# A change to a kernel

A Trainium2 kernel in raw Bass. Each change is traced through the code before it is run; then its result is given, and at the end why.

## The inputs

From the reference program:

~~~python
kernel_name = 'mk_xattn_seq_d4_seqx_r4_c09a52'
~~~

The reference program's inputs, by name, type and shape:

~~~text
x: float32 [8, 112, 256]
ctx_1024: float32 [8, 375, 256]
mask_Bx1xSxS2_ff0: float32 [8, 1, 112, 375]
L0_xattn_sa_ln_g: float32 [256]
L0_xattn_sa_ln_b: float32 [256]
L0_xattn_sa_in_w: float32 [768, 256]
L0_xattn_sa_in_b: float32 [768]
L0_xattn_sa_out_w: float32 [256, 256]
L0_xattn_sa_out_b: float32 [256]
L0_xattn_ca_q_ln_g: float32 [256]
L0_xattn_ca_q_ln_b: float32 [256]
L0_xattn_ca_kv_ln_g: float32 [256]
L0_xattn_ca_kv_ln_b: float32 [256]
L0_xattn_ca_in_w: float32 [768, 256]
L0_xattn_ca_in_b: float32 [768]
L0_xattn_ca_out_w: float32 [256, 256]
L0_xattn_ca_out_b: float32 [256]
L0_xattn_moe_ln_g: float32 [256]
L0_xattn_moe_ln_b: float32 [256]
L0_xattn_router_w: float32 [8, 256]
L0_xattn_router_b: float32 [8]
L0_xattn_e_fc1_w: float32 [8, 1024, 256]
L0_xattn_e_fc1_b: float32 [8, 1024]
L0_xattn_e_fc2_w: float32 [8, 256, 1024]
L0_xattn_e_fc2_b: float32 [8, 256]
L1_xattn_ln1a_g: float32 [256]
L1_xattn_ln1a_b: float32 [256]
L1_xattn_ln1b_g: float32 [256]
L1_xattn_ln1b_b: float32 [256]
L1_xattn_ln2a_g: float32 [256]
L1_xattn_ln2a_b: float32 [256]
L1_xattn_ln2b_g: float32 [256]
L1_xattn_ln2b_b: float32 [256]
L1_xattn_sa_qw: float32 [256, 256]
L1_xattn_sa_qb: float32 [256]
L1_xattn_sa_kw: float32 [256, 256]
L1_xattn_sa_kb: float32 [256]
L1_xattn_sa_vw: float32 [256, 256]
L1_xattn_sa_vb: float32 [256]
L1_xattn_sa_pw: float32 [256, 256]
L1_xattn_sa_pb: float32 [256]
L1_xattn_ca_qw: float32 [256, 256]
L1_xattn_ca_qb: float32 [256]
L1_xattn_ca_kw: float32 [256, 256]
L1_xattn_ca_kb: float32 [256]
L1_xattn_ca_vw: float32 [256, 256]
L1_xattn_ca_vb: float32 [256]
L1_xattn_ca_pw: float32 [256, 256]
L1_xattn_ca_pb: float32 [256]
L1_xattn_m1_w1: float32 [256, 1024]
L1_xattn_m1_b1: float32 [1024]
L1_xattn_m1_w2: float32 [1024, 256]
L1_xattn_m1_b2: float32 [256]
L1_xattn_m2_w1: float32 [256, 1024]
L1_xattn_m2_b1: float32 [1024]
L1_xattn_m2_w2: float32 [1024, 256]
L1_xattn_m2_b2: float32 [256]
L2_xattn_s1: float32 [256]
L2_xattn_wq_c: float32 [256, 16, 64]
L2_xattn_wk_c: float32 [256, 4, 64]
L2_xattn_wv_c: float32 [256, 4, 64]
L2_xattn_wo_c: float32 [1024, 256]
L2_xattn_s2: float32 [256]
L2_xattn_w1_1: float32 [256, 2048]
L2_xattn_w2_1: float32 [1024, 256]
L2_xattn_s3: float32 [256]
L2_xattn_wq_s: float32 [256, 16, 64]
L2_xattn_wk_s: float32 [256, 4, 64]
L2_xattn_wv_s: float32 [256, 4, 64]
L2_xattn_wo_s: float32 [1024, 256]
L2_xattn_s4: float32 [256]
L2_xattn_w1_2: float32 [256, 2048]
L2_xattn_w2_2: float32 [1024, 256]
L3_xattn_ln1_w: float32 [256]
L3_xattn_ln2_w: float32 [256]
L3_xattn_Wq: float32 [256, 1024]
L3_xattn_Wk: float32 [256, 256]
L3_xattn_Wv: float32 [256, 256]
L3_xattn_Wo: float32 [1024, 256]
L3_xattn_Wgate: float32 [256, 1024]
L3_xattn_Wup: float32 [256, 1024]
L3_xattn_Wdown: float32 [1024, 256]
~~~

## The kernel

This version passes the check below. Parts that the changes do not touch are left out, as marked.

~~~python
from contextlib import ExitStack
import numpy as np
import concourse.bass as bass
from concourse import mybir
F32 = mybir.dt.float32
I32 = mybir.dt.int32
ALU = mybir.AluOpType
ACT = mybir.ActivationFunctionType
AX_X = mybir.AxisListType.X
P = 128
B, S, D = 8, 112, 256
T = 375
KC, KP = 3, 125
H, HG = 16, 4
DC = D // P
E, FF = 8, 1024
FC = FF // P
HALF = B // 2 * S
NEG = -1.0e30
class Attn:
    def __init__(self, name, dh, cross, kind, eps, norm_ctx=False, mask=None, qk=None, qkv_bias=False, out_bias=None,
                 reads_ctx=False):
        self.name, self.dh, self.cross, self.kind, self.eps = name, dh, cross, kind, eps
        self.norm_ctx, self.mask, self.qk, self.qkv_bias, self.out_bias = norm_ctx, mask, qk, qkv_bias, out_bias
        self.reads_ctx = reads_ctx
        self.nk = T if cross else S
# ... lines 27 to 35 stand in the diff
        self.nprobs = 4
# ... lines 37 to 42 stand in the diff
            self.dve = {0: ["norm"], 2: ["cnorm"]} if norm_ctx else {0: ["norm"]}
        elif dh == 16:
            self.plan = {1: ["XT"], 2: ["Q", "K0"], 3: ["V0"]}
            self.dve = {0: ["norm"], 1: ["stats"]} if reads_ctx else {0: ["norm"]}
        elif cross:
# ... lines 48 to 54 stand in the diff
                self.dve = {0: ["norm"], 2: ["cnorm"],
# ... lines 56 to 63 stand in the diff
    def in_bank(self, bank, before=None):
        end = len(self.pieces) if before is None else self.pieces.index(before)
        return sum(self.bank_of[x] == bank for x in self.pieces[:end])
class Mlp:
    def __init__(self, name, kind, eps, act, out_bias=None, experts=1):
        self.name, self.kind, self.eps, self.act, self.out_bias, self.experts = name, kind, eps, act, out_bias, experts
BLOCKS = [
# ... lines 71 to 73 left out
    Attn("L1_sa", 16, False, "ln", 1e-6, mask="causal", qkv_bias=True, out_bias=2),
# ... lines 75 to 77 left out
    Attn("L2_ca", 64, True, "rms", 1e-6, qk="norm"),
    Mlp("L2_m1", "rms", 1e-6, "swiglu"),
    Attn("L2_sa", 64, False, "rms", 1e-6, qk="norm"),
    Mlp("L2_m2", "rms", 1e-6, "swiglu"),
    Attn("L3_ca", 64, True, "rms", 1e-6, norm_ctx=True, mask="input", qk="rope"),
# ... lines 83 to 86 left out
    def __init__(self, i, o):
        self.i, self.o = i, o
    def __add__(self, k):
        return Batch(self.i, self.o + k)
def parity(m):
    return (m if isinstance(m, int) else m.o) % 2
# ... lines 93 to 110 stand in the diff
            at["qk"] += B * bool(blk.qk)
            at["ctx"] += B // 2 * (blk.cross or blk.reads_ctx)
            at["mask"] += B // 2 * (blk.mask == "input")
            at["wat"] += 1
        else:
            at["xn"] += 1
            at["out"] += B * (1 if blk.experts == 1 else blk.experts + 1)
            at["ff"] += blk.experts * 2 * FC
            at["hh"] += 4
            at["wml"] += 1
# ... lines 121 to 123 left out
def columns():
    at, n = {}, 0
    def put(name, width):
        nonlocal n
        at[name] = n
        n += width
    for blk in BLOCKS:
# ... lines 131 to 133 left out
        if isinstance(blk, Attn):
# ... lines 135 to 159 left out
def build(nc, x, ctx, mask, consts, rows, b2, rbias, attn_w, mlp_w, out):
    with ExitStack() as es:
        def sb(name, shape, dt=F32):
            return es.enter_context(nc.sbuf_tensor(name, shape, dt))
        def sem(name):
            return es.enter_context(nc.semaphore(name))
# ... lines 166 to 172 left out
        xn = sb("xn", [S, D])
        wat = sb("wat", [P, 5 * FF])
        wml = sb("wml", [P, 8 * FF + 2 * FC])
# ... lines 176 to 186 left out
        sizes = dict(qz=2 * H * S, kT=2 * DC * T, pT=4 * KC * HG * S, probs=6 * 448, ms=2 * 448, oT=8 * S,
                     cn=KC * D, hT=DC * S, cT=DC * T, qt=FF, kt=KC * D, sq=FF)
        arena = sb("arena", [P, sum(sizes.values())])
        view, a0 = {}, 0
# ... lines 191 to 193 left out
        qz = view["qz"].rearrange("p (t h s) -> p t h s", t=2, h=H)
        kT = view["kT"].rearrange("p (t c k) -> p t c k", t=2, c=DC)
        pT = view["pT"].rearrange("p (t k h s) -> p t k h s", t=4, k=KC, h=HG)
        probs = view["probs"].rearrange("p (t k) -> p t k", t=6)
        ms = view["ms"].rearrange("p (t k) -> p t k", t=2)
        oT = view["oT"].rearrange("p (c s) -> p c s", s=S)
        cn = view["cn"].rearrange("p (k d) -> p k d", k=KC)
        hT = view["hT"].rearrange("p (c s) -> p c s", c=DC)
        cT = view["cT"].rearrange("p (c k) -> p c k", c=DC)
        qt, sq = view["qt"], view["sq"]
        kt = view["kt"].rearrange("p (k d) -> p k d", k=KC)
# ... lines 205 to 217 left out
        big1 = gsc[:, 256:768].rearrange("p (b i j) -> p b i j", b=B, i=E)
        gcur = gsc[:, 224:240].rearrange("p (t b) -> p t b", t=2)
        gT = arena[0:E, g1 + 4 * HALF + 1024:g1 + 4 * HALF + 1024 + B * S]
        big2 = sb("big2", [S, 512])[:, :].rearrange("p (b i j) -> p b i j", b=B, i=E)
        gates = sb("gates", [S, E, B])
        rstd8 = sb("rstd8", [S, B])
# ... lines 224 to 231 stand in the diff
        wat_loaded = [sem("wat_loaded0"), sem("wat_loaded1")]
        wml_loaded = [sem("wml_loaded0"), sem("wml_loaded1")]
        ctx_loaded = [sem("ctx_loaded0"), sem("ctx_loaded1")]
        mask_loaded = [sem("mask_loaded0"), sem("mask_loaded1")]
# ... lines 236 to 242 stand in the diff
        qk_ready = sem("qk_ready")
        kr_ready = sem("kr_ready")
        rope_step = sem("rope_step")
        scored, masked, maxed = sem("scored"), sem("masked"), sem("maxed")
# ... lines 247 to 252 stand in the diff
        h_full, h_done = sem("h_full"), sem("h_done")
        gate_full, gate_exp, gate_ready = sem("gate_full"), sem("gate_exp"), sem("gate_ready")
        gt_full, gt_done = sem("gt_full"), sem("gt_done")
        block = es.enter_context(nc.Block())
        PREV_CROSS = {}
        last = None
        for n, blk in enumerate(BLOCKS):
            if isinstance(blk, Attn) and blk.cross:
                PREV_CROSS[n] = last
                last = n
        ATTN = [n for n, blk in enumerate(BLOCKS) if isinstance(blk, Attn)]
        MLPS = [n for n, blk in enumerate(BLOCKS) if isinstance(blk, Mlp)]
        def wat_at(n):
            return (5 * FF // 2) * (ATTN.index(n) % 2) if BLOCKS[n].dh == 16 else 0
        def attn_weights(n):
            blk, o = BLOCKS[n], wat_at(n)
            dq = blk.cq * P
            wq = wat[:, o:o + DC * dq].rearrange("p (k n) -> p k n", k=DC)
            o += DC * dq
            wk = wat[:, o:o + DC * D].rearrange("p (k n) -> p k n", k=DC)
            o += DC * D
            wv = wat[:, o:o + DC * D].rearrange("p (k n) -> p k n", k=DC)
            o += DC * D
            wo = wat[:, o:o + blk.cq * D].rearrange("p (k n) -> p k n", k=blk.cq)
# ... lines 277 to 280 left out
        def mlp_weights(n, half=None):
# ... lines 282 to 284 left out
            w1 = wml[:, o:o + DC * w1n].rearrange("p (k n) -> p k n", k=DC)
            o += DC * w1n
            w2 = wml[:, o:o + FC * D].rearrange("p (f n) -> p f n", f=FC)
# ... lines 288 to 307 left out
        def batches(eng, body):
            body(0)
            with eng.Fori(0, B // 2 - 1) as i:
                body(Batch(i, 1))
                body(Batch(i, 2))
            body(B - 1)
            body(B)
        def count(base, per, b, k=0):
            if isinstance(b, int):
                return b * per + (base + k)
            return b.i * (2 * per) + max(b.o * per + base + k, 1)
        def more(b):
            return not isinstance(b, int) or b < B - 1
        def lagged(b, s, lag, units):
            b, s = (b, s - lag) if s >= lag else (b + -1, s - lag + units)
            return None if isinstance(b, int) and not 0 <= b < B else (b, s)
# ... lines 324 to 333 left out
        def wait(eng, s, value):
            if isinstance(value, int) and value <= 0:
                return
            eng.wait_ge(s, value)
        @block.sync
        def _(sp):
            def load_attn(n):
# ... lines 341 to 345 left out
                sp.dma_start(wat[:, o:o + attn_width(blk)], attn_w[n]).then_inc(wat_loaded[i % 2], 16)
            def load_mlp(n):
# ... lines 348 to 351 left out
                sp.dma_start(wml[:, WH * half:WH * half + mlp_width(blk)], mlp_w[n]).then_inc(wml_loaded[half], 16)
            def load_context(n):
# ... lines 354 to 363 left out
                for m in range(B):
# ... lines 365 to 368 left out
                    elif m >= 2:
                        if blk.norm_ctx:
                            sp.wait_ge(cn_ready, st["cn"] + m - 1)
                        else:
                            sp.wait_ge(w_full, st["w"] + (m - 2) * np_ + blk.pieces.index("CT1") + 1)
                        if blk.mask == "input":
                            sp.wait_ge(masked, st["masked"] + (m - 1) * blk.units)
# ... lines 376 to 379 left out
            sp.dma_start(bias_rows[:, :, :], rows.partition_broadcast(P)).then_inc(loaded, 16)
            sp.dma_start(rb_row[:, :], rbias.partition_broadcast(P)).then_inc(loaded, 16)
# ... lines 382 to 404 left out
        def _(pe):
            def attention(n):
                blk, st = BLOCKS[n], START[n]
                np_, units, gu, lag = len(blk.pieces), blk.units, blk.gu, blk.lag
                wq, wk, wv, wo = attn_weights(n)
                mm = nc.tensor.matmul
                def piece(m, name, outs_before):
# ... lines 412 to 414 left out
                    wait(pe, done, value - 1)
                    if outs_before is not None and blk.bank_of[name] == 0:
                        wait(pe, out_done, outs_before)
# ... lines 418 to 421 left out
                    if name == "XT":
                        pe.wait_ge(xn_ready, count(st["xn"], 1, m, 1))
# ... lines 424 to 426 left out
                    elif name in ("CT0", "CT1"):
                        c = int(name[2])
                        if blk.norm_ctx:
                            pe.wait_ge(cn_ready, count(st["cn"], 1, m, 1))
                        else:
                            pe.wait_ge(ctx_loaded[par], half * 16 + (st["ctx"] * 16 + 16))
# ... lines 433 to 448 left out
                    elif name in ("V0", "V1", "KP0", "KP1"):
# ... lines 450 to 452 left out
                        for i, q in enumerate(chunks):
                            for k2 in range(DC):
                                last = mm(ps[0:blk.kp, W_BANK, i * D:(i + 1) * D], kv[:, k2, q * blk.kp:(q + 1) * blk.kp],
                                          w[:, k2], start=k2 == 0, stop=k2 == DC - 1)
                    elif name in ("QP0", "QP1"):
                        i = int(name[2])
                        for k2 in range(DC):
                            last = mm(ps[0:S, W_BANK, :], hT[:, k2], wq[:, k2, i * 512:(i + 1) * 512],
                                      start=k2 == 0, stop=k2 == DC - 1)
                    elif name in ("QT0", "QT1"):
                        i = int(name[2])
                        if i == 0:
                            pe.wait_ge(qk_ready, count(st["qk"], 1, m, 1))
                        for r in range(4):
                            last = nc.tensor.transpose(ps[:, W_BANK, r * S:(r + 1) * S],
                                                       qt[0:S, (4 * i + r) * P:(4 * i + r + 1) * P], ident[0:S, 0:S])
                    elif name in ("KT0", "KT1"):
                        c = int(name[2])
                        if c == 0:
                            pe.wait_ge(*((kr_ready, count(0, 1, m, 1)) if blk.qk == "rope" else (qk_ready, count(st["qk"], 1, m, 1))))
                        for q in range(blk.kc):
                            last = nc.tensor.transpose(ps[:, W_BANK, q * blk.kp:(q + 1) * blk.kp],
                                                       kt[0:blk.kp, q, c * P:(c + 1) * P], ident[0:blk.kp, 0:blk.kp])
                    last.then_inc(w_full, 1)
                def scores(b, s):
                    free = masked if blk.mask else exped
                    base = st["masked"] if blk.mask else st["unit"]
# ... lines 480 to 485 stand in the diff
                                  qz[:, parity(b), head_of(u) if blk.dh == 16 else u],
# ... lines 487 to 494 stand in the diff
                            o = (i * blk.kc + q) * S
                            last = nc.tensor.transpose(ps[0:blk.kp, T_BANK + s % 2, o:o + S],
                                                       buf[:, i * blk.nk + q * blk.kp:i * blk.nk + (q + 1) * blk.kp],
# ... lines 498 to 504 stand in the diff
                        wait_evacuated(pe, blk, st, b, [x for x in blk.pieces if x[0] == "V"])
                    if g == 3 and blk.no == 2:
                        pe.wait_ge(o_done, count(st["o"], blk.no, b, 1))
                    kp = blk.kp
                    for q in range(blk.kc):
                        if blk.dh == 16:
                            for i in range(HG):
                                c = g // 2
                                last = mm(ps[32 * i:32 * i + 32, O_BANK, c * S:(c + 1) * S], vz16[0:kp, par, q, head_of(g * HG + i)],
                                          pT[0:kp, g % 4, q, i], start=g % 2 == 0 and q == 0,
                                          stop=g % 2 == 1 and q == blk.kc - 1, skip_group_check=True)
                        else:
# ... lines 517 to 522 stand in the diff
                    k = sum(blk.bank_of[x] == 0 for x in blk.early) if more(prep + -1) else 0
                    wait(pe, w_done[0], count(st["w0"], blk.in_bank(0), prep, k))
                    for c in range(blk.cq):
                        last = mm(ps[0:S, W_BANK, 0:D], oT[:, c], wo[:, c], start=c == 0, stop=c == blk.cq - 1)
                    last.then_inc(out_full, 1)
                pe.wait_ge(wat_loaded[st["wat"] % 2], 16 * (st["wat"] // 2 + 1))
                for name in blk.pieces:
                    piece(0, name, None)
                def body(b):
                    for s in steps(b, blk, blk.out_step + 1):
# ... lines 533 to 541 stand in the diff
                            project(b + -1, min(b + 1, B) if isinstance(b, int) else b + 1)
                        if more(b):
                            for name in blk.plan.get(s, []):
                                piece(b + 1, name, count(st["out"], 1, b) if name not in blk.early else None)
                batches(pe, body)
            def feed_forward(n):
                blk, st = BLOCKS[n], START[n]
                mm = nc.tensor.matmul
                glu = blk.act != "gelu"
                pe.wait_ge(xn_ready, st["xn"] + 1)
                for b2_ in range(B // 2):
                    for c in range(DC):
                        for j in range(2):
                            last = nc.tensor.transpose(ps[:, T_BANK + b2_, (c * 2 + j) * S:(c * 2 + j + 1) * S],
                                                       xnA[:, 2 * b2_ + j, c * P:(c + 1) * P], ident[0:S, 0:S])
                    last.then_inc(h_full, 1)
                pe.wait_ge(h_done, st["hh"] + 4)
                if blk.experts > 1:
                    rw = cs("rw", DC * E).rearrange("p (k e) -> p k e", k=DC)
                    for b in range(B):
                        for k2 in range(DC):
                            last = mm(ps[0:S, T_BANK, b * E:(b + 1) * E], hA[:, k2, b * S:(b + 1) * S], rw[:, k2],
# ... lines 564 to 566 left out
                    for b in range(B):
                        last = nc.tensor.transpose(ps[0:E, T_BANK + 1 + b // 4, (b % 4) * S:(b % 4 + 1) * S], gates[:, :, b],
# ... lines 569 to 576 left out
                def expert(base_f, base_o, w1, w2, e_wait):
                    e_wait()
                    nb = 4
                    for half in range(2):
                        for f in range(FC):
# ... lines 582 to 591 left out
                            else:
                                wait(pe, f_done, base_f + (t - 1))
# ... lines 594 to 611 left out
                if blk.experts == 1:
                    w1, w2, _ = mlp_weights(n)
# ... lines 614 to 616 left out
                else:
                    with pe.Fori(0, E // 2) as i:
                        for half in range(2):
                            w1, w2, _ = mlp_weights(n, half)
# ... lines 621 to 624 left out
            for n, blk in enumerate(BLOCKS):
                wait(pe, out_done, START[n]["out"])
                (attention if isinstance(blk, Attn) else feed_forward)(n)
        @block.scalar
        def _(act):
            go = nc.scalar.activation
            def attention(n):
                blk, st = BLOCKS[n], START[n]
                np_, units, lag, nk = len(blk.pieces), blk.units, blk.lag, blk.nk
                kp = blk.kp
                def piece(m, name):
# ... lines 636 to 638 left out
                    act.wait_ge(w_full, count(st["w"], np_, m, k + 1))
# ... lines 640 to 652 left out
                    elif name in ("K0", "K1"):
                        for i, c in enumerate([int(name[1])] if blk.cross else range(DC)):
                            last = go(kT[:, par, c, 0:nk], W[:, i * S:i * S + nk], ACT.Identity,
                                      bias=cs(blk.name + "_bk", DC)[:, c:c + 1])
                    elif name in ("V0", "V1"):
                        chunks = ([0, 1] if name == "V0" else [2]) if blk.cross else [0]
                        for i, q in enumerate(chunks):
                            src = W[0:kp, i * D:(i + 1) * D]
                            if blk.dh == 16:
                                dst = vz[0:kp, par, q * H * 32:(q + 1) * H * 32]
                                dst = bass.AP(tensor=dst.tensor, offset=dst.offset, ap=[list(dst.ap[0]), [64, 8], [48, 2], [1, 16]])
                                last = go(dst, src.rearrange("p (a z d) -> p a z d", z=2, d=16), ACT.Copy)
                            else:
                                last = go(vz64[0:kp, par, q], src, ACT.Copy)
                    elif name in ("QP0", "QP1"):
                        i = int(name[2])
                        last = go(qt[0:S, i * 512:(i + 1) * 512], W[0:S], ACT.Copy)
                    elif name in ("KP0", "KP1"):
                        chunks = ([0, 1] if name == "KP0" else [2]) if blk.cross else [0]
                        last = go(kt[0:kp, chunks[0]:chunks[-1] + 1], W[0:kp, 0:len(chunks) * D].rearrange("p (k d) -> p k d", d=D),
                                  ACT.Copy)
                    elif name in ("QT0", "QT1"):
                        i = int(name[2])
                        for z in range(2):
                            last = go(qz[:, par, 8 * i + 4 * z:8 * i + 4 * z + 4], W[:, 0:4 * S].rearrange("p (r s) -> p r s", s=S),
                                      ACT.Identity, scale=cs("mask64", 2)[:, z:z + 1])
                    elif name in ("KT0", "KT1"):
                        c = int(name[2])
# ... lines 681 to 688 stand in the diff
                        last = go(probs[0:S, s % blk.nprobs, i * nk:(i + 1) * nk], src[:, i * nk:(i + 1) * nk], ACT.Exp,
                                  bias=negmax[:, u:u + 1], accum_out=rowsum[:, u:u + 1])
                    last.then_inc(exped, 1)
                def evacuate(b, o):
                    act.wait_ge(av_done, count(st["group"], 4 // blk.wg, b, 4 if blk.no == 1 else o + 1))
                    if blk.dh == 16:
                        for c in range(DC):
                            last = go(oT[:, c], ps[:, O_BANK, c * S:(c + 1) * S], ACT.Identity,
                                      bias=cs(blk.name + "_bv", DC)[:, c:c + 1])
                    else:
                        last = go(oT[:, 4 * o:4 * o + 4], ps[:, O_BANK, 0:4 * S].rearrange("p (r s) -> p r s", s=S), ACT.Copy)
                    last.then_inc(o_done, 1)
                for name in blk.pieces:
                    piece(0, name)
                def body(b):
                    for s in steps(b, blk, lag + 1):
# ... lines 705 to 711 stand in the diff
                            elif blk.no == 2 and g % 2 == 1:
                                evacuate(at[0], g // 2)
                        if more(b):
                            for name in blk.plan.get(s, []):
                                piece(b + 1, name)
                batches(act, body)
            def feed_forward(n):
                blk, st = BLOCKS[n], START[n]
                for b2_ in range(B // 2):
                    act.wait_ge(h_full, st["hh"] + b2_ + 1)
                    for c in range(DC):
                        bias = cs(blk.name + "_b", DC)[:, c:c + 1] if blk.kind == "ln" else 0.0
                        last = go(hA[:, c, 2 * b2_ * S:(2 * b2_ + 2) * S], ps[:, T_BANK + b2_, c * 2 * S:(c + 1) * 2 * S],
                                  ACT.Identity, bias=bias, scale=cs(blk.name + "_g", DC)[:, c:c + 1])
                    last.then_inc(h_done, 1)
                if blk.experts > 1:
                    act.wait_ge(gate_exp, 1)
                    go(lexp, rank, ACT.Exp).then_inc(gate_exp, 1)
                    act.wait_ge(gt_full, 1)
                    for h in range(2):
                        last = go(gT[:, h * HALF:(h + 1) * HALF], ps[0:E, T_BANK + 1 + h, 0:HALF], ACT.Copy)
                    last.then_inc(gt_done, 1)
                def expert(base_f, base_o, b1):
                    for half in range(2):
                        for f in range(FC):
# ... lines 737 to 739 left out
                            if blk.act == "gelu":
                                if t == 0:
                                    act.wait_ge(out_full, base_o)
                                go(G[:, f, cols], ps[:, t % 4, 0:HALF], ACT.Gelu, bias=b1[:, f:f + 1]).then_inc(f_done, 1)
                            elif blk.act == "silu":
                                if t >= 2:
                                    act.wait_ge(f_done, base_f + (t - 1))
                                go(ta[:, t % 2], ps[:, 2 * (t % 2), 0:HALF], ACT.Silu).then_inc(f_act, 1)
                            else:
                                act.wait_ge(fu_read, base_f2 + (t + 1))
                                go(tb[:, t % 2], ta[:, t % 2], ACT.Sigmoid, scale=1.702).then_inc(f_act, 1)
# ... lines 751 to 763 left out
            for n, blk in enumerate(BLOCKS):
                wait(act, out_done, START[n]["out"])
                (attention if isinstance(blk, Attn) else feed_forward)(n)
        @block.vector
        def _(dve):
# ... lines 769 to 820 left out
            def attention(n):
                blk, st = BLOCKS[n], START[n]
                np_, units, lag, nk, kp = len(blk.pieces), blk.units, blk.lag, blk.nk, blk.kp
                gu = blk.gu
# ... lines 825 to 827 left out
                def extra(name, m, link):
                    par, half = parity(m), pair(m)
                    if name == "stats":
                        dve.wait_ge(ctx_loaded[par], half * 16 + (st["ctx"] * 16 + 16))
# ... lines 832 to 835 left out
                    elif name == "norm":
                        if not isinstance(m, int) or m > 0:
                            dve.wait_ge(w_full, count(st["w"], np_, m, blk.pieces.index("XT") + 1 - np_))
                        one = slice(m, m + 1) if isinstance(m, int) else bass.ds(m.i * 2 + m.o, 1)
                        mean = mv8[0:S, one, 0:1].rearrange("p b o -> p (b o)")
                        normalise(xn[:, :], xs(m), blk.kind, rstd8[:, one], mean).then_inc(xn_ready, 1)
                    elif name == "cnorm":
                        dve.wait_ge(ctx_loaded[par], half * 16 + (st["ctx"] * 16 + 16))
                        if not isinstance(m, int) or m > 0:
                            dve.wait_ge(w_full, count(st["w"], np_, m, blk.pieces.index("CT1") + 1 - np_))
# ... lines 846 to 849 left out
                    elif name == "qsq":
                        dve.wait_ge(*evacuated(blk, st, m, "QP1"))
# ... lines 852 to 869 left out
                    elif name == "ksc":
                        k3 = kt[0:kp, 0:blk.kc].rearrange("p k (h d) -> p (k h) d", d=64)
                        v.tensor_tensor(k3, k3, rstd[0:kp, H:H + 4 * blk.kc].unsqueeze(2).broadcast_to([kp, 4 * blk.kc, 64]),
                                        ALU.mult).then_inc(qk_ready, 1)
                    elif name in ("kr0", "kr1", "kr2", "kr3"):
                        k4 = kt[0:KP].rearrange("p k (h d) -> p k h d", d=64)
                        s4 = sq[0:KP, 0:KC * D].rearrange("p (k h d) -> p k h d", k=KC, d=64)
                        for q in range(KC):
                            cos = cs("cosk", KC * 64, KP)[:, q * 64:(q + 1) * 64].unsqueeze(1)
                            sin = cs("sink", KC * 64, KP)[:, q * 64:(q + 1) * 64].unsqueeze(1)
                            if name == "kr0":
                                if q == 0:
                                    dve.wait_ge(*evacuated(blk, st, m, "KP1"))
# ... lines 883 to 892 left out
                def piece(m, name):
# ... lines 894 to 896 left out
                    dve.wait_ge(w_full, count(st["w"], np_, m, k + 1))
                    m16 = cs("mask16", 8).unsqueeze(2).broadcast_to([P, 8, S])
                    for i, c in enumerate(range(DC) if name == "Q" else [int(name[1])]):
                        W = ps[:, blk.w_banks[blk.bank_of[name]], i * S:(i + 1) * S]
                        last = v.scalar_tensor_tensor(qz[:, par, 8 * c:8 * c + 8], W.unsqueeze(1).broadcast_to([P, 8, S]),
                                                      cs(blk.name + "_bq", DC)[:, c:c + 1], m16, ALU.add, ALU.mult)
                    last.then_inc(w_done[blk.bank_of[name]], 1)
                def maxima(b, s):
                    par, half = parity(b), pair(b)
                    dve.wait_ge(scored, count(st["unit"], units, b, s + 1))
                    src = ps[0:S, S_BANK + s % blk.s_banks, 0:blk.heads * nk].rearrange("p (h k) -> p h k", k=nk)
                    if blk.mask:
                        wait(dve, exped, count(st["unit"], units, b, s - 1))
                        if blk.mask == "input":
                            if s == 0:
                                dve.wait_ge(mask_loaded[par], half * 16 + 16)
                            add = mask_sb[:, par].unsqueeze(1)
                        else:
                            add = cs("causal", S, S).unsqueeze(1).broadcast_to([S, HG, S])
                        dst = ms[0:S, s % 2, 0:blk.heads * nk].rearrange("p (h k) -> p h k", k=nk)
                        v.tensor_tensor(dst, src, add, ALU.add).then_inc(masked, 1)
                        dve.wait_ge(masked, count(st["masked"], units, b, s + 1))
                        src = dst
                    v.tensor_reduce(negmax[:, s * blk.heads:(s + 1) * blk.heads], src, AX_X, ALU.max, negate=True).then_inc(maxed, 1)
                def reciprocals(b, s):
                    dve.wait_ge(exped, count(st["unit"], units, b, s + 1))
# ... lines 923 to 929 stand in the diff
                    if blk.cross:
                        last = v.tensor_copy(pT[0:kp, g % 4, :, s % HG], T_[:, 0:KC * S].rearrange("p (k s) -> p k s", s=S))
# ... lines 932 to 937 stand in the diff
                    if blk.out_bias is not None:
                        links[0](v.tensor_tensor(xo[:, 0], W, bias_rows[0:S, blk.out_bias], ALU.add))
                        v.tensor_tensor(xs(b), xo[:, 0], xs(b), ALU.add).then_inc(out_done, 1)
                    else:
                        v.tensor_tensor(xs(b), W, xs(b), ALU.add).then_inc(out_done, 1)
                link = Links(chain[0])
# ... lines 944 to 946 left out
                for s in range(units):
                    for name in blk.dve.get(s, []):
                        extra(name, 0, link)
                    for name in blk.plan.get(s, []):
# ... lines 951 to 954 left out
                def body(b):
                    if b == 0:
                        link = Links(start + c0)
                    elif b == B:
                        link = Links(start + B * c0 + (B - 1) * cu + context.k)
                    else:
                        link = Links(count(start + c0 - cu, c0 + cu, b))
                    links[0] = link
                    if blk.reads_ctx and b == B - 1:
                        dve.wait_ge(ctx_read, B)
# ... lines 965 to 978 stand in the diff
                            for name in blk.dve.get(s, []):
                                extra(name, b + 1, link)
                            for name in blk.plan.get(s, []):
                                piece(b + 1, name)
                    if b == B:
                        chain[0] = start + B * (c0 + cu) + context.k
                batches(dve, body)
            def feed_forward(n):
# ... lines 987 to 992 left out
                if blk.experts > 1:
                    dve.wait_ge(gate_full, 1)
                    link(v.tensor_tensor(logits, ps[0:S, T_BANK, 0:B * E].rearrange("p (b e) -> p b e", b=B),
                                         rb_row[0:S].rearrange("p (b e) -> p b e", b=B), ALU.add))
# ... lines 997 to 1014 left out
                    for b in range(B):
                        dve.wait_ge(out_full, st["out"] + b + 1)
                        v.tensor_tensor(X[:, b], ps[0:S, T_BANK + b % 2, 0:D], X[:, b], ALU.add).then_inc(out_done, 1)
                    chain[0] += link.k
                    base = chain[0]
                    with dve.Fori(0, E // 2) as i:
# ... lines 1021 to 1023 left out
                        for half in range(2):
                            for b in range(B):
                                dve.wait_ge(out_full, i * (2 * B) + (st["out"] + B + half * B + b + 1))
                                v.scalar_tensor_tensor(X[:, b], ps[0:S, T_BANK + b % 2, 0:D], gcur[:, half, b:b + 1], X[:, b],
                                                       ALU.mult, ALU.add).then_inc(out_done, 1)
                    chain[0] += E // 2
                    return
                if blk.act != "gelu":
                    ba, bf = GLU_BASE[n]
                    for t in range(2 * FC):
                        half, f = t // FC, t % FC
                        cols = slice(half * HALF, (half + 1) * HALF)
                        dve.wait_ge(f_full, st["ff"] + t + 1)
                        g_ps, u_ps = ps[:, 2 * (t % 2), 0:HALF], ps[:, 2 * (t % 2) + 1, 0:HALF]
                        if blk.act == "swiglu":
# ... lines 1039 to 1041 left out
                            link(v.scalar_tensor_tensor(tc[:, t % 2], tc[:, t % 2], 1.0, ta[:, t % 2], ALU.add, ALU.mult))
                            dve.wait_ge(f_act, ba + t + 1)
                            v.tensor_tensor(G[:, f, cols], tc[:, t % 2], tb[:, t % 2], ALU.mult).then_inc(f_done, 1)
                        else:
                            dve.wait_ge(f_act, ba + t + 1)
                            v.tensor_tensor(G[:, f, cols], u_ps, ta[:, t % 2], ALU.mult).then_inc(f_done, 1)
                for b in range(B):
                    dve.wait_ge(out_full, st["out"] + b + 1)
                    W = ps[0:S, T_BANK + b % 2, 0:D]
                    if blk.out_bias is not None:
                        link(v.tensor_tensor(xo[:, b % 2], W, bias_rows[0:S, blk.out_bias], ALU.add))
                        v.tensor_tensor(X[:, b], xo[:, b % 2], X[:, b], ALU.add).then_inc(out_done, 1)
                    else:
                        v.tensor_tensor(X[:, b], W, X[:, b], ALU.add).then_inc(out_done, 1)
                chain[0] += link.k
            v.memset(var[:, :], 1.0).then_inc(step, 1)
            dve.wait_ge(step, 1)
            chain[0] = 1
            dve.wait_ge(loaded, NLOAD)
            for n, blk in enumerate(BLOCKS):
                wait(dve, out_done, START[n]["out"])
# ... lines 1063 to 1068 stand in the diff
                np_, units, nk = len(blk.pieces), blk.units, blk.nk
                s3 = sq[0:S].rearrange("p (h d) -> p h d", d=64)
                q3 = qt[0:S].rearrange("p (h d) -> p h d", d=64)
                def rotate(name, m):
                    k = int(name[2])
                    cos = cs("cosq", 64, S).unsqueeze(1)
                    sin = cs("sinq", 64, S).unsqueeze(1)
                    if k == 0:
                        pool.wait_ge(*evacuated(blk, st, m, "QP1"))
                    if k < 2:
                        d, o = slice(32 * k, 32 * k + 32), slice(32 - 32 * k, 64 - 32 * k)
                        ins = pool.tensor_tensor(sr3[:, :, d], q3[:, :, o], sin[:, :, d].broadcast_to([S, H, 32]), ALU.mult)
                    elif k < 4:
                        h = slice(8 * (k - 2), 8 * (k - 1))
                        if k == 2:
                            pool.wait_ge(rope_step, count(0, 4, m, 2))
                        ins = pool.tensor_tensor(q3[:, h], q3[:, h], cos.broadcast_to([S, 8, 64]), ALU.mult)
                    else:
                        h = slice(8 * (k - 4), 8 * (k - 3))
                        if k == 4:
                            pool.wait_ge(rope_step, count(0, 4, m, 4))
                        ins = pool.tensor_tensor(q3[:, h], q3[:, h], sr3[:, h], ALU.add)
                    if k < 4:
                        ins.then_inc(rope_step, 1)
# ... lines 1093 to 1099 stand in the diff
                order = [x for s in sorted(blk.pool) for x in blk.pool[s]]
                for name in order:
                    rotate(name, 0)
                def body(b):
                    for s in steps(b, blk, 0):
                        if more(b):
# ... lines 1106 to 1112 stand in the diff
                    wait(pool, out_done, START[n]["out"])
                    attention(n)
def pack_columns(a):
    return a.reshape(-1, P).T
def chunked(w):
    k = w.shape[0] // P
    return w.reshape(k, P, -1).transpose(1, 0, 2).reshape(P, -1)
def kernel(**inputs):
# ... lines 1121 to 1137 left out
    for blk, pre in (("L0_sa", "sa"), ("L0_ca", "ca")):
# ... lines 1139 to 1178 left out
    w1, w2, b1 = a[L0 + "e_fc1_w"], a[L0 + "e_fc2_w"], a[L0 + "e_fc1_b"]
# ... lines 1180 to 1196 left out
~~~

## The check

Each version is built for the chip and then run in the instruction-level simulator with its race detector on. The run must end, and the outputs must be finite and agree with the reference within bounds. A version can fail by a data race, a semaphore race, a deadlock, NaN or inf, wrong values, a read of memory that it has not written, or a refusal by the build. The simulator fills memory that was never written with NaN and refuses most reads of bytes that still belong to an earlier tile.

## Change 1, to the kernel above

~~~diff
--- before.py
+++ after.py
@@ -27,9 +27,10 @@
         self.kp = KP if cross else S
         self.kc = KC if cross else 1
         self.cq = H * dh // P
-        self.heads = 1 if cross else HG
-        self.units = H // self.heads
-        self.gu = HG // self.heads
+        self.keys_first = qk == "norm"
+        self.heads = 1 if cross and not self.keys_first else HG
+        self.units = 4 * self.kc if self.keys_first else H // self.heads
+        self.gu = self.units // 4
         self.no = 1 if dh == 16 else 2
         self.wg = 1 if dh == 16 else 2
         self.lag = 3 if cross else 2
@@ -37,6 +38,10 @@
         self.s_banks = 4 if cross else 2
         self.w_banks = [7] if cross else [7, 2]
         self.out_step = 5 if cross else 3
+        if self.keys_first:
+            self.lag = 2 if cross else 1
+            self.w_banks = [7, 5] if cross else [7, 5, 2, 3]
+            self.out_step = 3 if cross else 2
         self.dve, self.pool = {}, {}
         if dh == 16 and cross:
             self.plan = {2: ["XT"], 4: ["CT0"], 6: ["Q0"], 8: ["CT1"], 9: ["Q1"], 11: ["K0"], 12: ["K1"], 13: ["V0"], 14: ["V1"]}
@@ -48,7 +53,9 @@
             self.plan = {2: ["CT0"], 3: ["CT1"], 4: ["XT"], 6: ["QP0"], 7: ["QP1"], 8: ["KP0"], 9: ["KP1"],
                          10: ["V0"], 11: ["V1"], 12: ["QT0"], 13: ["QT1"], 14: ["KT0"], 15: ["KT1"]}
             if qk == "norm":
-                self.dve = {0: ["norm"], 7: ["qsq"], 8: ["qss"], 9: ["ksq", "kss"], 10: ["rsq"], 11: ["qsc", "ksc"]}
+                self.plan = {0: ["CT0"], 1: ["CT1"], 2: ["XT"], 3: ["KP0"], 4: ["KP1", "QP0"], 5: ["QP1"], 6: ["V0"], 7: ["V1"],
+                             9: ["QT0"], 10: ["QT1"], 11: ["KT0", "KT1"]}
+                self.dve = {0: ["norm"], 5: ["ksq", "kss"], 6: ["qsq", "qss"], 7: ["rsq"], 8: ["qsc", "ksc"]}
             else:
                 self.plan = {4: ["XT"], 6: ["QP0"], 7: ["QP1"], 8: ["CT0"], 9: ["CT1"], 10: ["KP0"], 11: ["KP1"],
                              12: ["V0"], 13: ["V1"], 14: ["QT0", "QT1"], 15: ["KT0", "KT1"]}
@@ -56,8 +63,8 @@
                             11: ["kr0"], 12: ["kr1"], 13: ["kr2"], 14: ["kr3"]}
                 self.pool = {8: ["qr0"], 9: ["qr1"], 10: ["qr2"], 11: ["qr3"], 12: ["qr4"], 13: ["qr5"]}
         else:
-            self.plan = {1: ["XT", "QP0", "QP1"], 2: ["KP0", "V0"], 3: ["QT0", "QT1", "KT0", "KT1"]}
-            self.dve = {0: ["norm"], 2: ["qsq", "qss", "ksq", "kss", "rsq", "qsc", "ksc"]}
+            self.plan = {0: ["XT", "QP0", "QP1"], 1: ["KP0", "V0"], 3: ["QT0", "QT1", "KT0", "KT1"]}
+            self.dve = {0: ["norm"], 1: ["qsq", "qss", "ksq", "kss", "rsq", "qsc", "ksc"]}
         self.pieces = [x for s in sorted(self.plan) for x in self.plan[s]]
         self.bank_of = {x: i % len(self.w_banks) for i, x in enumerate(self.pieces)}
         self.early = [x for s in sorted(self.plan) if s < self.out_step for x in self.plan[s]]
@@ -93,18 +100,20 @@
 def pair(m):
     return m // 2 if isinstance(m, int) else m.i + m.o // 2
 def starts():
-    at = dict(w=0, w0=0, w1=0, out=0, xn=0, cn=0, unit=0, masked=0, group=0, o=0, qk=0, ctx=0, mask=0, ff=0, hh=0, wat=0, wml=0)
+    at = dict(w=0, w0=0, w1=0, w2=0, w3=0, turn=0, pair=0, out=0, xn=0, cn=0, unit=0, masked=0, group=0, o=0, qk=0, ctx=0, mask=0, ff=0, hh=0, wat=0, wml=0)
     rows = []
     for blk in BLOCKS:
         rows.append(dict(at))
         if isinstance(blk, Attn):
             at["w"] += B * len(blk.pieces)
-            at["w0"] += B * blk.in_bank(0)
-            at["w1"] += B * blk.in_bank(1)
+            for w in range(4):
+                at[f"w{w}"] += B * blk.in_bank(w)
             at["out"] += B
             at["xn"] += B
             at["cn"] += B * blk.norm_ctx
             at["unit"] += B * blk.units
+            at["turn"] += B * blk.units * (not blk.keys_first)
+            at["pair"] += B * 2 * blk.keys_first
             at["masked"] += B * blk.units * bool(blk.mask)
             at["group"] += B * H // HG // blk.wg
             at["o"] += B * blk.no
@@ -224,8 +233,12 @@
         stat8, mv8 = sb("stat8", [S, B, 6]), sb("mv8", [S, B, 2])
         tc = arena[:, a0 - 2 * HALF:a0].rearrange("p (t n) -> p t n", t=2)
         sr3 = sb("rotated", [S, FF])[:, :].rearrange("p (h d) -> p h d", d=64)
+        psums = sb("psums", [KP, HG, HG * S])
+        ones = sb("ones", [P, 64])
+        inverse = view["probs"][:, 0:HG * S]
         ps = es.enter_context(nc.psum_tensor("ps", [P, 8, 512], F32))
         S_BANK, T_BANK, O_BANK, W_BANK = 0, 4, 6, 7
+        L_BANK = 4
         cs = lambda name, n=1, p=P: cst[0:p, COL[name]:COL[name] + n]
         ident = cs("ident", P)
         loaded = sem("loaded")
@@ -236,7 +249,7 @@
         stored = sem("stored")
         zeroed = sem("zeroed")
         w_full = sem("w_full")
-        w_done = [sem("w_done0"), sem("w_done1")]
+        w_done = [sem(f"w_done{w}") for w in range(4)]
         out_full, out_done = sem("out_full"), sem("out_done")
         ctx_read = sem("ctx_read")
         xn_ready, cn_ready = sem("xn_ready"), sem("cn_ready")
@@ -247,6 +260,8 @@
         exped, recipd, scaled = sem("exped"), sem("recipd"), sem("scaled")
         transposed, turned = sem("transposed"), sem("turned")
         av_done, o_done = sem("av_done"), sem("o_done")
+        part_summed, summed = sem("part_summed"), sem("summed")
+        inverted = sem("inverted")
         step = sem("step")
         f_full, f_act, f_done = sem("f_full"), sem("f_act"), sem("f_done")
         fu_read = sem("fu_read")
@@ -480,6 +495,11 @@
                     wait(pe, free, count(base, units, b, s - blk.s_banks + 1))
                     if s == 0:
                         wait_evacuated(pe, blk, st, b, [x for x in blk.pieces if x in ("Q", "Q0", "Q1", "K0", "K1", "QT0", "QT1", "KT0", "KT1")])
+                    if blk.keys_first:
+                        g, q = divmod(s, blk.kc)
+                        mm(ps[0:blk.kp, S_BANK + s % blk.s_banks, 0:HG * S], kT[:, parity(b), g // 2, q * blk.kp:(q + 1) * blk.kp],
+                           qz[:, parity(b), HG * g:HG * (g + 1)], start=True, stop=True).then_inc(scored, 1)
+                        return
                     for i in range(blk.heads):
                         u = s * blk.heads + i
                         last = mm(ps[0:S, S_BANK + s % blk.s_banks, i * blk.nk:(i + 1) * blk.nk],
@@ -487,8 +507,8 @@
                                   kT[:, parity(b), u // 8, 0:blk.nk], start=True, stop=True)
                     last.then_inc(scored, 1)
                 def turn(b, s):
-                    pe.wait_ge(scaled, count(st["unit"], units, b, s + 1))
-                    wait(pe, turned, count(st["unit"], units, b, s - 1))
+                    pe.wait_ge(scaled, count(st["turn"], units, b, s + 1))
+                    wait(pe, turned, count(st["turn"], units, b, s - 1))
                     buf = probs[0:S, s % blk.nprobs]
                     for i in range(blk.heads):
                         for q in range(blk.kc):
@@ -498,7 +518,12 @@
                                                        ident[0:S, 0:S])
                     last.then_inc(transposed, 1)
                 def weigh(b, g):
-                    pe.wait_ge(turned, count(st["unit"], units, b, (g + 1) * gu))
+                    if not blk.keys_first:
+                        pe.wait_ge(turned, count(st["turn"], units, b, (g + 1) * gu))
+                    elif blk.kc > 1:
+                        pe.wait_ge(summed, count(0, 4, b, g + 1))
+                    else:
+                        pe.wait_ge(exped, count(st["unit"], units, b, g + 1))
                     par = parity(b)
                     if g == blk.wg - 1:
                         wait(pe, o_done, count(st["o"], blk.no, b))
@@ -517,6 +542,11 @@
                             for z in range(2):
                                 last = mm(ps[64 * z:64 * z + 64, O_BANK, 0:HG * S], vz64[0:kp, par, q, (g - 1 + z) * 64:(g + z) * 64],
                                           pT[0:kp, (g - 1 + z) % 4, q], start=q == 0, stop=q == blk.kc - 1, skip_group_check=True)
+                    if blk.keys_first:
+                        for z in range(2):
+                            sums = psums[0:kp, g - 1 + z] if blk.kc > 1 else pT[0:kp, g - 1 + z, 0]
+                            last = mm(ps[64 * z:64 * z + 64, L_BANK, 0:HG * S], ones[0:kp], sums, start=True, stop=True,
+                                      skip_group_check=True)
                     last.then_inc(av_done, 1)
                 def project(b, prep):
                     pe.wait_ge(o_done, count(st["o"], blk.no, b, blk.no))
@@ -533,9 +563,9 @@
                         if b != B:
                             scores(b, s)
                         at = lagged(b, s, lag, units)
-                        if at:
+                        if at and not blk.keys_first:
                             turn(*at)
-                        at = lagged(b, s, lag + 1, units)
+                        at = lagged(b, s, lag + 1 - blk.keys_first, units)
                         if at and at[1] % (gu * blk.wg) == gu * blk.wg - 1:
                             weigh(at[0], at[1] // gu)
                         if s == blk.out_step and b != 0:
@@ -681,8 +711,15 @@
                         last = go(kT[:, par, c, 0:nk], W[:, 0:nk], ACT.Copy)
                     last.then_inc(w_done[blk.bank_of[name]], 1)
                 def exps(b, s):
-                    act.wait_ge(maxed, count(st["unit"], units, b, s + 1))
-                    wait(act, transposed, count(st["unit"], units, b, s - blk.nprobs + 1))
+                    if blk.keys_first:
+                        act.wait_ge(scored, count(st["unit"], units, b, s + 1))
+                        g, q = divmod(s, blk.kc)
+                        wait(act, av_done, count(st["group"], 2, b, g // 2 - 1))
+                        go(pT[0:kp, g, q], ps[0:kp, S_BANK + s % blk.s_banks, 0:HG * S].rearrange("p (h s) -> p h s", s=S), ACT.Exp)\
+                            .then_inc(exped, 1)
+                        return
+                    act.wait_ge(maxed, count(st["turn"], units, b, s + 1))
+                    wait(act, transposed, count(st["turn"], units, b, s - blk.nprobs + 1))
                     src = ms[0:S, s % 2] if blk.mask else ps[0:S, S_BANK + s % blk.s_banks]
                     for i in range(blk.heads):
                         u = s * blk.heads + i
@@ -705,7 +742,7 @@
                         if b != B:
                             exps(b, s)
                         at = lagged(b, s, lag + 1, units)
-                        if at and at[1] % blk.gu == blk.gu - 1:
+                        if at and not blk.keys_first and at[1] % blk.gu == blk.gu - 1:
                             g = at[1] // blk.gu
                             if blk.no == 1 and g == 3:
                                 evacuate(at[0], 0)
@@ -923,7 +960,7 @@
                     us = slice(s * blk.heads, (s + 1) * blk.heads)
                     v.reciprocal(rinv[:, us], rowsum[:, us]).then_inc(recipd, 1)
                 def copy_turned(b, s):
-                    dve.wait_ge(transposed, count(st["unit"], units, b, s + 1))
+                    dve.wait_ge(transposed, count(st["turn"], units, b, s + 1))
                     g = s // gu
                     wait(dve, av_done, count(st["group"], 4 // blk.wg, b, g - 3 if blk.wg == 1 else g // 2 - 1))
                     T_ = ps[0:kp, T_BANK + s % 2]
@@ -932,6 +969,24 @@
                     else:
                         last = v.tensor_copy(pT[0:kp, g % 4, 0], T_[:, 0:HG * S].rearrange("p (h s) -> p h s", s=S))
                     last.then_inc(turned, 1)
+                def add_chunks(b, s):
+                    g, q = divmod(s, blk.kc)
+                    if q == 0:
+                        return
+                    dve.wait_ge(exped, count(st["unit"], units, b, s + 1))
+                    new = pT[0:kp, g, q].rearrange("p h s -> p (h s)")
+                    if q == 1:
+                        v.tensor_tensor(psums[0:kp, g], pT[0:kp, g, 0].rearrange("p h s -> p (h s)"), new, ALU.add)\
+                            .then_inc(part_summed, 1)
+                    else:
+                        dve.wait_ge(part_summed, count(0, 4, b, g + 1))
+                        v.tensor_tensor(psums[0:kp, g], psums[0:kp, g], new, ALU.add).then_inc(summed, 1)
+                def divide(b, p):
+                    dve.wait_ge(av_done, count(st["group"], 2, b, p + 1))
+                    v.reciprocal(inverse, ps[:, L_BANK, 0:HG * S]).then_inc(inverted, 1)
+                    dve.wait_ge(inverted, count(st["pair"], 2, b, p + 1))
+                    v.tensor_tensor(oT[:, 4 * p:4 * p + 4], ps[:, O_BANK, 0:HG * S].rearrange("p (r s) -> p r s", s=S),
+                                    inverse.rearrange("p (r s) -> p r s", s=S), ALU.mult).then_inc(o_done, 1)
                 def update(b):
                     dve.wait_ge(out_full, count(st["out"], 1, b, 1))
                     W = ps[0:S, W_BANK, 0:D]
@@ -965,14 +1020,18 @@
                         context_statistics(context)
                         link = links[0] = Links(context.base + context.k)
                     for s in steps(b, blk, blk.out_step + 1):
-                        if b != B:
+                        if b != B and not blk.keys_first:
                             maxima(b, s)
                         at = lagged(b, s, 1, units)
-                        if at:
+                        if at and not blk.keys_first:
                             reciprocals(*at)
+                        elif at and blk.kc > 1:
+                            add_chunks(*at)
                         at = lagged(b, s, lag, units)
-                        if at:
+                        if at and not blk.keys_first:
                             copy_turned(*at)
+                        elif at and at[1] % (2 * gu) == 2 * gu - 1:
+                            divide(at[0], at[1] // (2 * gu))
                         if s == blk.out_step and b != 0:
                             update(b + -1)
                         if more(b):
@@ -1063,6 +1122,7 @@
                 (attention if isinstance(blk, Attn) else feed_forward)(n)
         @block.gpsimd
         def _(pool):
+            pool.memset(ones[:, :], 1.0)
             pool.memset(vz[:, :, :], 0.0).then_inc(zeroed, 1)
             def attention(n):
                 blk, st = BLOCKS[n], START[n]
@@ -1093,7 +1153,7 @@
                     elif k == 5:
                         ins.then_inc(qk_ready, 1)
                 def scale(b, s):
-                    pool.wait_ge(recipd, count(st["unit"], units, b, s + 1))
+                    pool.wait_ge(recipd, count(st["turn"], units, b, s + 1))
                     p3 = probs[0:S, s % blk.nprobs, 0:blk.heads * nk].rearrange("p (h k) -> p h k", k=nk)
                     r3 = rinv[:, s * blk.heads:(s + 1) * blk.heads].unsqueeze(2).broadcast_to([S, blk.heads, nk])
                     pool.tensor_tensor(p3, p3, r3, ALU.mult).then_inc(scaled, 1)
@@ -1106,7 +1166,8 @@
                             for name in blk.pool.get(s, []):
                                 rotate(name, b + 1)
                         scale(b, s)
-                batches(pool, body)
+                if not blk.keys_first:
+                    batches(pool, body)
             pool.wait_ge(loaded, NLOAD)
             for n, blk in enumerate(BLOCKS):
                 if isinstance(blk, Attn):
~~~

### Trace

1. The hunks, in the diff's order.
 - `Attn`: `keys_first` for `qk == "norm"` (L2_ca, L2_sa). L2_ca gets heads 4, units 12, gu 3; L2_sa gets units 4, gu 1.
 - `lag` 2/1, `w_banks` [7,5] and [7,5,2,3], `out_step` 3/2 (cross/self).
 - New `plan` and `dve` steps for both kinds.
 - `starts`: counters w2, w3, turn, pair.
 - New SBUF `psums`, `ones`; `inverse` over `view["probs"]`; `L_BANK = 4`.
 - Semaphores: four `w_done`, plus `part_summed`, `summed`, `inverted`.
 - PE: `scores` puts keys on partitions; `turn` counts by `turn`; `weigh` gets new waits and a row-sum matmul; the loop skips `turn` and moves `weigh` to `lag`.
 - ACT: `exps` writes pT directly; `evacuate` is skipped for these blocks.
 - DVE: `add_chunks`, `divide`; `maxima`, `reciprocals`, `copy_turned` are skipped.
 - Pool: memset of `ones`; `scale` counts by `turn`; no body for these blocks.

2. Constants and banks. For L2_ca, S banks are 0 to 3, W banks 7 and 5, L is 4 and O is 6. For L2_sa, S banks are 0 and 1 (`s_banks` 2) and W banks 7, 5, 2, 3. No two roles share a bank, and `turn`, the user of banks 4 and 5, does not run here. HG*S = 448 fp32 = 1792 bytes, within one 2 KiB bank.

3. `scores`: is the head mapping kept? `QT` writes heads 8i+4z to 8i+4z+3 masked to half z, so group g uses kT chunk g//2 and half g%2. The new operands are `kT[..., g // 2, ...]` and `qz[..., HG * g:HG * (g + 1)]`. For g = 3 that is chunk 1 and heads 12 to 15, and V is taken at (g-1+z)*64. The mapping holds.

4. `exps` and pT reuse. At b=1, g=0, `wait(act, av_done, count(st["group"], 2, b, g // 2 - 1))` is base + 2 - 1 = base + 1, the first pair of batch 0, which read pT groups 0 and 1. At g=2 it is base + 2, the second pair. S bank reuse waits `exped` through `free`, since `blk.mask` is absent. Both are closed.

5. `add_chunks`, L2_ca. For g=0: s=1 writes `psums[.., 0]` and increments `part_summed`; s=2 waits `part_summed` ≥ 1 and increments `summed`; `weigh` for g=1 waits `summed` ≥ 2. Overwriting psums in the next batch follows `exped` of that batch, whose ACT instruction waited for the `av_done` of the reader. The in-place DVE step has its semaphore, as the Trainium skill on VectorE demands, because the drain does not make a same-engine read-after-write safe. This one closes.

6. `ones`: the memset has no increment of its own. The `vz` memset with `zeroed` follows on Pool, and each core does its share of one before the other, so completion of the second covers the first. Pool's later `scaled` increments reach PE in earlier blocks. First read is in L2_ca, so the bytes are written.

7. `inverse` aliases probs. In these blocks neither ACT nor Pool touches probs, and block entry waits `out_done`. `divide` reads one PSUM tensor per instruction, reciprocal then multiply, with `inverted` between them. The next `weigh` of the bank waits `o_done`, so bank 4 and bank 6 are not overwritten early.

8. oT reuse, old kernel. `oT` is `8*S` columns, single-buffered, with cq = 8. `evacuate` waits only `av_done`, so here protection of oT against the next batch comes from PE order: project(b-1) issued before the `weigh` whose `av_done` releases the next writer. The Trainium skill on TensorE says matmuls complete in program order, so that inference is sound when the order exists. Old self: `weigh` at lag 3, so (b,1) fell at step 0 of batch b+1 and project(b-1) at step 3 of batch b, earlier. Order existed.

9. oT reuse, L2_ca. `weigh` fires when at[1] % 6 == 5, with lag 2: (b,5) at s=7, and (b-1,11) at s=1. `project(b-1)` is at s=3. So project(b-1) precedes weigh(b,1), and divide(b,0) waits on that `av_done`. Closed for the cross block.

10. oT reuse, L2_sa. units 4, lag 1, gu*wg = 2, `out_step` 2. PE for b=1:
 - s=0: lagged gives (0,3), `weigh(0,3)`.
 - s=1: (1,0), nothing.
 - s=2: (1,1), `weigh(1,1)` first, because `if at and at[1] % (gu * blk.wg) == ...` stands above `if s == blk.out_step and b != 0`; then `project(0)`.
 So here weigh(1,1) precedes project(0). Does anything else hold the writer? DVE for b=1, s=2: lagged gives (1,1), 1 % 2 == 1, hence `divide(1, 0)`, placed before `update(b + -1)`. It waits `av_done` at base + 2 + 1, given by weigh(1,1), and its own `inverted`. It then writes `oT[:, 0:4]`. Meanwhile project(0) reads `oT[:, c]` for c 0 to 7, after `o_done` ≥ base + 2, which divide(0,1) already gave.

11. Could another wait order them? The only signal after project(0) is `out_full`, and DVE waits for it in `update`, after `divide(1,0)`. `weigh(1,1)` waits for `o_done` base + 2 and `exped`, neither of which follows project(0). project(0) may also wait `w_done[0]`, which only delays the read. Nothing orders the read of oT columns 0 to 3 before the DVE write. The same pattern recurs for every middle b (b=4, s=2: weigh(4,1), then project(3)) up to b=7, s=2. At b=8 no new divide(8,0) exists.

12. Remaining places. PE step 0 of L2_sa issues `XT` waiting `xn_ready`; DVE step 0 runs divide(b-1,1), then norm, and weigh(b-1,3) came before `XT`, so no cycle. In L2_ca, KP1 in bank 0 at s=4 waits `out_done` from the update at DVE s=3, which needs project at PE s=3: no cycle. `ksq` at 5 follows KP1 at 4. The lines 412 to 414 that choose the bank counter are left out. Space: psums adds 7168 bytes and ones 256; the total cannot be formed from what is printed.

13. Weighing. The one certain fault is in L2_sa from b=1: DVE's write of `oT[:, 0:4]` and PE's read in project(b-1) are unordered on every schedule. Wrong values are a possible consequence, depending on timing, but the unordered pair itself does not depend on it. The race detector should be expected to report it.

Verdict before the run: it fails with a data race (chance of passing: 6 in 100).

### Result

The version failed with a data race.

~~~text
RaceCondition: Single-core race (core 0)
WRITE(arena) without proper synchronization with prior op READ(arena) which is PE instruction #5014, but this WRITE is only synchronized with PE instructions through #5013.
Prior Instruction I-4674 :  PE Matmult wait:S[w_done0]>=R[PE_tmp_4671] out=[dt.float32@ps_set+3584:[[4096, 112], [1, 256]]] in=[dt.float32@wat_set+3072:[[5120, 128], [1, 256]], dt.float32@arena_set+14044:[[19498, 128], [1, 112]]] start_tensor_calc=True stop_tensor_calc=False tile_size=(128, 128) tile_position=(0, 0) 
Current Instruction I-12522 : DVE TensorTensor wait:S[inverted]>=R[DVE_tmp_12519] out=[dt.float32@arena_set+14044:[[19498, 128], [1, 448]]] in=[dt.float32@ps_set+3072:[[4096, 128], [1, 448]], dt.float32@arena_set+10460:[[19498, 128], [1, 448]]] op=AluOpType.mult  update:S[o_done]++1
~~~

## Trying a fix

Steps 10 and 11 found this fault. The prior `Matmult`, PE #5014, is `project`'s first read of oT at `arena_set+14044`, into bank 7. The current DVE write is `divide`'s multiply, synchronised only through #5013, which `weigh` issued before `project`.

~~~diff
--- before.py
+++ after.py
@@ -566,9 +566,9 @@
                         if at and not blk.keys_first:
                             turn(*at)
+                        if s == blk.out_step and b != 0:
+                            project(b + -1, min(b + 1, B) if isinstance(b, int) else b + 1)
                         at = lagged(b, s, lag + 1 - blk.keys_first, units)
                         if at and at[1] % (gu * blk.wg) == gu * blk.wg - 1:
                             weigh(at[0], at[1] // gu)
-                        if s == blk.out_step and b != 0:
-                            project(b + -1, min(b + 1, B) if isinstance(b, int) else b + 1)
                         if more(b):
                             for name in blk.plan.get(s, []):
~~~

With `project(b-1)` ahead of `weigh(b,1)`, the `av_done` that releases `divide(b,0)` follows every read of oT. No count or space changes. The other self blocks also swap `weigh(b,0)` and `project(b-1)` at step 3, but `project` waits only for work that other engines issue at earlier steps, so no cycle appears. A later fault, or wrong values at the end, could still have been hidden. Chance of passing: 85 in 100.

The patched version passed the check.

The run confirms that this order clears the race in the simulator, with agreeing outputs; nothing was run on a chip. The patch cures L2_sa. It orders more than needed in L1_sa, where `weigh(b,0)` now also comes after `project(b-1)`, and gives up `weigh` ahead of a stalled `project`. A narrower place, untested, is the self-block `out_step` of 2, set to 1. What the forecast says of other self blocks beyond L1_sa rests on left-out `BLOCKS` lines.

## Why change 1 failed

The deciding rule is the Trainium skill's on TensorE, that matmuls complete in program order: a semaphore raised by a later matmul vouches for every earlier read. Before the change, `project` held the earlier place, and that order protected the single copy of `oT`. A chip could be harmed: engines run unsynchronised, and `project` may still stall on `w_done[0]` while DVE writes.

The trace in hindsight. The forecast of the trace was right, by the right cause, found in steps 10 and 11.

Step 2, "No two roles share a bank", holds for the S, W, L and O banks that it lists, but is too broad as a statement about all users of a bank: `project` writes `ps[0:S, W_BANK, 0:D]`, bank 7, which is also the first of `w_banks`; the waits on `w_done[0]` and `out_done` guard that sharing.

Step 11, "The only signal after project(0) is `out_full`", is false: `scored` from s=3 and `w_full` from the QT and KT pieces at s=3 also follow. `divide(1,0)` waits for none of them, so the finding stands.

Step 12 noted the left-out lines 412 to 414 and the space total. The patched version's pass settles, in the simulator, the doubts on these and on `ones`, `inverse`, `psums` and step order.

To carry over. When a change shortens a pipeline's lag or moves the step of a stage, recheck for each block variant every single-copy buffer protected only by issue order: its last reader must still be issued before the instruction, on the same engine, whose semaphore releases the next writer, or a wait must order the two.
